# A change to a kernel

A Trainium2 kernel in raw Bass. Each change is traced through the code before it is run; then its result is given, and at the end why.

## The inputs

The reference program's inputs, by name, type and shape:

~~~text
L0_attn_u: float32 [4, 1024, 256]
L0_attn_Wq: float32 [256, 256]
L0_attn_bq: float32 [256]
L0_attn_Wk: float32 [256, 256]
L0_attn_bk: float32 [256]
L0_attn_Wv: float32 [256, 256]
L0_attn_bv: float32 [256]
L0_attn_ssm_k_kernel: float32 [256, 512]
L0_attn_ssm_k_D: float32 [256]
L0_attn_ssm_kernel: float32 [32, 512]
L0_attn_D: float32 [32]
L0_attn_Wo: float32 [256, 256]
L0_attn_bo: float32 [256]
L0_ffn_Wr: float32 [256, 8]
L0_ffn_W1: float32 [8, 256, 1024]
L0_ffn_W2: float32 [8, 1024, 256]
L0_c: float32 [4, 256]
L0_wmod: float32 [256, 1536]
~~~

## The kernel

This version passes the check below. Parts that the changes do not touch are left out, as marked.

~~~python
from contextlib import ExitStack, contextmanager
import numpy as np
import concourse.bass as bass
from concourse import mybir
ALU = mybir.AluOpType
ACT = mybir.ActivationFunctionType
AX = mybir.AxisListType
F32 = mybir.dt.float32
I32 = mybir.dt.int32
U32 = mybir.dt.uint32
F32R = mybir.dt.float32r
P = 128
B, L, D = 4, 1024, 256
TB = L // P
TILES = B * TB
DC = D // P
NJ = 8
HEADS = D // NJ
TAPS = 512
HALF = TAPS
FREQS = 2 * HALF
JT = FREQS // P
JR = JT // 2
JP = JT // 2
UNITS = 2 * B
COLS = D // 2
CT = HALF // P
# ... lines 28 to 30 left out
PAD = P + TAPS + P
# ... lines 32 to 49 left out
FIRST, PAIR, LAST = range(GROUPS), range(GROUPS, 3 * GROUPS), range(GROUPS, 2 * GROUPS)
PIECE = 512
PIECES = 2 * DC * F // PIECE
PIECES_OF = tuple(tuple(range(PIECES * g // GROUPS, PIECES * (g + 1) // GROUPS)) for g in range(GROUPS))
PIECES_OF_FIRST = ((),) + tuple(tuple(range(PIECES * g // (GROUPS - 1), PIECES * (g + 1) // (GROUPS - 1)))
# ... lines 55 to 59 left out
MODS = 6
SA, CA, GA, SB, CB, GB = range(MODS)
EPS = 1e-5
BANK = 512
ARENA = 27648
def constants():
    block, parity, sample = np.meshgrid(np.arange(CT // 2), np.arange(2), np.arange(P), indexing="ij")
# ... lines 67 to 89 left out
class Chain:
    def __init__(self, eng, sem):
        self.eng, self.sem, self.base, self.n = eng, sem, 0, 0
    def link(self, instruction):
        self.n += 1
        instruction.then_inc(self.sem, 1)
        self.eng.wait_ge(self.sem, self.base + self.n)
# ... lines 97 to 104 left out
def adaln_block(nc, u, w_qkv, b_all, k_taps, kD, ssm, sD, w_out, Wr, W1, W2, cT, wmod, K, out):
    with ExitStack() as ctx:
        def sb(name, shape, dt=F32):
            return ctx.enter_context(nc.sbuf_tensor(name, shape, dt))
        def sem(name):
            return ctx.enter_context(nc.semaphore(name))
        qkv = sb("qkv", [P, TILES, WIDE])
        qkv_at = nc.sbuf_base - 4 * TILES * WIDE
        arena = sb("arena", [P, ARENA])
# ... lines 114 to 116 left out
        ps = ctx.enter_context(nc.psum_tensor("ps", [P, 8, BANK], F32))
        def parts(name, start, shape):
            size = int(np.prod(shape[1:]))
            return parts_at(name, (start, start + size), shape)
        def parts_at(name, starts, shape):
            return [nc.alloc_sbuf_tensor_at(f"{name}_{part}", shape, F32R, offset=arena_at + 4 * start)
                    for start, part in zip(starts, ("high", "low"))]
        def region(start, size):
# ... lines 125 to 134 stand in the diff
        clamp_b = region(T0 + 3328, D)
        x_buf = [region(R1 + 2048 * i, 2048).rearrange("p (t d) -> p t d", t=TB) for i in range(2)]
        h_full = [region(T0 + BANK * i, BANK) for i in range(2)]
        hT_parts = [parts_at(f"hT{i}", (R2 + 2048 * i, (FT, IT)[i] + 2048), [P, DC, L]) for i in range(2)]
        wqkv_parts = [parts_at("wqkv0", (KK0, KK0 + 1536), [P, 3 * D]),
                      parts_at("wqkv1", (KK0 + 768, MA0), [P, 3 * D])]
        wqkvT = region(WQ0, 1536).rearrange("p (c n) -> p c n", c=DC)
        woT = region(WO0, 512).rearrange("p (c n) -> p c n", c=DC)
        bias = region(BI0, 1024)
        dft = region(FT, 2048).rearrange("p (c m) -> p c m", c=CT)
        idft = region(IT, 2048).rearrange("p (j t) -> p j t", j=JP)
# ... lines 146 to 148 left out
        folded_even, folded_odd_0, folded_odd_1 = (region(start, 2048).rearrange("p (j h e) -> p j h e", j=JP, h=2)
                                                   for start in (R2, R2 + 2048, IT + 2048))
        tmp = [region(T0 + 2048 * i, 2048).rearrange("p (j h e) -> p j h e", j=JR, h=2) for i in range(2)]
# ... lines 152 to 164 left out
        logits, _, top_v, top_f, first, second, routed, slot_t = (routing[:, a] for a in range(8))
# ... lines 166 to 187 left out
        lane_first = arena_r[:, IT:IT + 4096].rearrange("p (t n) -> p t n", n=P)
        lane_second = qkv_r[:, 16:32, 0:D].rearrange("p t (o n) -> p t o n", n=P)
        code_0 = arena_r[:, KK0:KK0 + TILES * BLOCKS].rearrange("p (t n) -> p t n", n=BLOCKS)
        code_of = [arena_r[:, start:start + TILES * REST].rearrange("p (t n) -> p t n", n=REST)
                   for start in (KK0 + TILES * BLOCKS, IT)]
        w_raw = [qkv[:, 16 * i:16 * i + 16, 0:D] for i in range(2)]
        w1_parts = [parts(f"w1_{i}", start, [P, DC * F]) for i, start in enumerate((R1, IT))]
        w2_parts = [arena_r[:, FT:FT + 4096].rearrange("p (a f d) -> p a f d", a=2, d=D),
                    qkv_r[:, 0:16, 2 * D:3 * D].rearrange("p (a f) d -> p a f d", a=2)]
        hid_parts = parts("hidden", KK0, [P, FC * BANK])
        xeT_parts = [[arena_r[:, R2 + 1024 * (2 * a + dc) + 256:R2 + 1024 * (2 * a + dc) + 768] for dc in range(DC)]
                     for a in range(2)]
        y_sb = [region(R2 + 1024 * i, D) for i in range(RING)]
        gate_rows, x_rows, prob_rows = (qkv[:, 16:16 + BLOCKS, lo:hi] for lo, hi in ((D, 2 * D), (2 * D, 3 * D), (3 * D, WIDE)))
        ident = sb("ident_sb", [P, P])
        group_ones = sb("group_ones_sb", [P, P])
# ... lines 204 to 209 stand in the diff
        modT = sb("modT", [P, 4, DC, B])
        stats = sb("stats", [P, TB, 6])
        mean_var = sb("mean_var", [P, TB, 2])
        std = sb("std", [P, TB])
        shift = sb("shift", [P, TB])
        wr_sb = sb("wr_sb", [P, DC, E])
        sD_sb = sb("sD_sb", [HEADS, 1])
        digit_int = sb("digit_int_sb", [P, 3 * BITS // 2 + 3], I32)
        digit_unit = sb("digit_unit_sb", [P, BITS // 2])
        reached = sb("reached", [P, 3])
        digit = sb("digit", [P, 1])
        expert_id = sb("expert_id_sb", [P, E])
        slot_base = sb("slot_base_sb", [P, 1])
        theta = sb("theta", [P, 1], I32)
        base = sb("base", [P, 3], I32)
        cand = sb("cand", [P, 3], I32)
        accepted = sb("accepted", [P, 1], I32)
        count = sb("count", [P, 3])
        need = sb("need", [P, 1])
        row_total = sb("row_total", [P, 1])
        before = sb("before", [P, 1])
        mod_dram = nc.dram_tensor("mod_scratch", [B, 4 * D], F32)
        ssm_dram = nc.dram_tensor("ssm_scratch", [HEADS, PAD], F32)
# ... lines 233 to 238 stand in the diff
        eps_set, exp_c, siluT_ready, modT_psum, modT_ready, mod_psum, mod_read, mod_ready, mod_out = (
            sem(n) for n in ("eps_set", "exp_c", "siluT_ready", "modT_psum", "modT_ready", "mod_psum", "mod_read",
                             "mod_ready", "mod_out"))
        ident_in, wo_in = sem("ident_in"), sem("wo_in")
        kkT_ready, kk_spec_psum, ssm_ready, ssm_out = (
            sem(n) for n in ("kkT_ready",
                             "kk_spec_psum", "ssm_ready", "ssm_out"))
        kk_copied = sem("kk_copied")
        x_in = [sem(f"x_in{i}") for i in range(2)]
        w_qkv_high, w_qkv_low, h_full_ready, hT_low = (
            sem(n) for n in ("w_qkv_high", "w_qkv_low", "h_full_ready", "hT_low"))
        var_ready, std_ready, x_shift_ready, h_ready, hT_psum, hT_high, qkv_psum, qkv_ready = (
            sem(n) for n in ("var_ready", "std_ready", "x_shift_ready", "h_ready", "hT_psum", "hT_high", "qkv_psum",
                             "qkv_ready"))
        spec_psum, spec_ready, parity_used, conv_psum, conv_ready, k_turned = (
            sem(n) for n in ("spec_psum", "spec_ready", "parity_used", "conv_psum", "conv_ready", "k_turned"))
        fold_ready = [sem(f"fold_ready{parity}") for parity in range(2)]
        toep_in = [sem(f"toep_in{i}") for i in range(2)]
        toep_high, toep_low, kv_ready, kv_high, kv_low, mix_psum, mix_read, mod_d_in = (
            sem(n) for n in ("toep_high", "toep_low", "kv_ready", "kv_high", "kv_low", "mix_psum", "mix_read", "mod_d_in"))
        x_again_in = [sem(f"x_again_in{i}") for i in range(2)]
        wo_ready, head_summed, yT_psum, yT_ready, attn_psum, x2_ready, var2_ready, std2_ready = (
            sem(n) for n in ("wo_ready", "head_summed", "yT_psum", "yT_ready", "attn_psum", "x2_ready",
                             "var2_ready", "std2_ready"))
        bo_ready, x_ready = sem("bo_ready"), sem("x_ready")
        shift_ready, norm2_ready, h2_psum, h2_ready, h2T_psum, h2T_ready, logit_psum, logit_ready = (
            sem(n) for n in ("shift_ready", "norm2_ready", "h2_psum", "h2_ready", "h2T_psum", "h2T_ready",
                             "logit_psum", "logit_ready"))
        centred, exp_done, gate_ready, gateT_psum, count_ready, count_psum, slots_ready, slotT_psum = (
            sem(n) for n in ("centred", "exp_done", "gate_ready", "gateT_psum", "count_ready",
                             "count_psum", "slots_ready", "slotT_psum"))
        w_high, w_low, xeT_high, xeT_low, hid_high, hid_low = (
            sem(n) for n in ("w_high", "w_low", "xeT_high", "xeT_low", "hid_high", "hid_low"))
        waited, table_in, gates_out, rows_out, x2_out = (
            sem(n) for n in ("waited", "table_in", "gates_out", "rows_out", "x2_out"))
        lanes_ready, codes_ready, code_psum, rest_copied, from_ready, to_ready = (
            sem(n) for n in ("lanes_ready", "codes_ready", "code_psum", "rest_copied", "from_ready", "to_ready"))
        w_in = [sem(f"w_in{i}") for i in range(2)]
        xe_in = [sem(f"xe_in{g}") for g in range(GROUPS)]
        xeT_psum, hid_psum, ye_psum, ye_part, ye_sum, ye_ready = (
            sem(n) for n in ("xeT_psum", "hid_psum", "ye_psum", "ye_part", "ye_sum", "ye_ready"))
        added = [sem(f"added{i}") for i in range(RING)]
        modT_ps = ps[:, 0, 0:4 * DC * B].rearrange("p (m c b) -> p m c b", m=4, c=DC)
# ... lines 282 to 287 left out
        u_tiles = u.rearrange("b (t p) d -> b p t d", p=P)
# ... lines 289 to 311 left out
        def spectral_product(dve, link, unit):
            def tt(o, a, b_, op):
                return nc.vector.tensor_tensor(o, a, b_, op)
            e = columns(unit)
            dve.wait_ge(spec_ready, JP * unit + JP + 4)
# ... lines 317 to 332 left out
            for parity, op in enumerate((ALU.add, ALU.subtract)):
                if unit >= 2 and parity == 0:
                    dve.wait_ge(conv_psum, CT * (unit - 2) + CT // 2)
                for part, v in enumerate((t0, s_im)):
                    j = part * JP // 2
                    last = tt(folded(unit, parity)[:, j:j + JP // 2], v[:, 0:JP // 2], v[:, JP // 2:JP], op)
                link(last)
                dve.sem_inc(fold_ready[parity], 1)
# ... lines 341 to 344 left out
            return w1_parts[q][part][:, PIECE * piece:PIECE * piece + PIECE].rearrange("p (s f) -> p s f", f=D)
        def raw_piece(q, piece):
            return w_raw[q][:, 2 * piece:2 * piece + 2]
        def at(pair, k):
            e, g = pair * 2 + k // GROUPS, k % GROUPS
            return e, g, pair * 2 * GROUPS + k, pair * 2 * BLOCKS + k // GROUPS * BLOCKS + FIRST_BLOCK[g], k // GROUPS * BLOCKS + FIRST_BLOCK[g]
        block = ctx.enter_context(nc.Block())
# ... lines 352 to 370 stand in the diff
                              (slot_base, "slot_base")):
                sp.dma_start(dst[:], K[name]).then_inc(consts_in, 16)
            sp.dma_start(wr_sb[:], Wr.rearrange("(c p) e -> p c e", p=P)).then_inc(consts_in, 16)
# ... lines 374 to 379 stand in the diff
            sp.wait_ge(mod_out, 16)
            sp.wait_ge(consts_in, 16 * 8)
            sp.wait_ge(idft_in, 16)
            stage_end(sp, 0)
            def load_toeplitz(h):
                shifted = bass.AP(ssm_dram, h * PAD, [[1, P], [1, TOEP]])
                sp.dma_start(toep_raw[h % 2], shifted).then_inc(toep_in[h % 2], 16)
            with sp.Fori(0, B) as b:
                for parity in range(2):
                    sp.wait_ge(conv_ready, 2 * CT * b + 2 * CT + (parity + 1) * CT // 2)
                    for half in range(2):
                        dst = tile_view[parity::2, half::2, bass.ds(b, 1), 2 * D:3 * D].rearrange("p t o n -> p t (o n)")
                        sp.dma_start(dst, k_stage[half * P // 2:(half + 1) * P // 2, parity::2]).then_inc(k_turned, 16)
# ... lines 393 to 397 left out
            for h in range(HEADS):
# ... lines 399 to 401 left out
                if h == 1:
                    sp.dma_start(woT, w_out.rearrange("(c p) n -> p c n", p=P)).then_inc(wo_in, 16)
                    for b in range(B):
                        sp.dma_start(mod_d[:, b].rearrange("p m d -> p (m d)"),
                                     mod_dram[b:b + 1, :].to_broadcast([P, 4 * D])).then_inc(mod_d_in, 16)
                if h == 3:
                    sp.wait_ge(mod_d_in, 16 * B)
                if 4 <= h < 4 + B:
                    sp.dma_start(row_tiles[h - 4, :, :, 0:D],
                                 mod_d[:, h - 4, 3:4, :].to_broadcast(ALL)).then_inc(gates_out, 16)
# ... lines 412 to 418 left out
            for b in range(2):
                sp.dma_start(x_again[b], u_tiles[b]).then_inc(x_again_in[b], 16)
            for b in range(B):
                sp.wait_ge(x2_ready, b + 1)
                if b + 2 < B:
                    sp.dma_start(x_again[b % 2], u_tiles[b + 2]).then_inc(x_again_in[b % 2], 16)
# ... lines 425 to 428 left out
            for b in range(B):
                if b == 0:
                    sp.wait_ge(attn_psum, B)
                    sp.dma_start(table, K["table"]).then_inc(table_in, 16)
# ... lines 433 to 441 left out
        def _(pool):
            chain = Chain(pool, chain_g)
            chain.link(nc.gpsimd.memset(ssm_pad[0:HEADS, :], 0.0))
            pool.dma_start(ssm_pad[0:HEADS, P:P + TAPS], ssm).then_inc(ssm_in, 16)
            pool.dma_start(sD_sb[:], sD.rearrange("(h o) -> h o", o=1)).then_inc(ssm_in, 16)
            pool.dma_start(kD_row[0:1, :], kD.rearrange("(o d) -> o d", o=1)).then_inc(kD_in, 16)
# ... lines 448 to 467 stand in the diff
                for s in range(2):
                    h = hh * 2 + s
                    pool.wait_ge(toep_high, h + 1)
                    nc.gpsimd.tensor_tensor(toep_parts[s][1][:], backwards(toep_raw[s]), toep_parts[s][0][:].bitcast(F32),
                                            ALU.subtract).then_inc(toep_low, 1)
                    for g in range(4):
                        pool.wait_ge(kv_high, 4 * h + g + 1)
                        quarter = slice(512 * g, 512 * g + 512)
                        nc.gpsimd.tensor_tensor(kv_parts[s][1][:, quarter], kv_flat[s][:, quarter],
                                                kv_parts[s][0][:, quarter].bitcast(F32), ALU.subtract).then_inc(kv_low, 1)
            def weights_low(e, pieces):
                q = e % 2
                for piece in pieces:
                    pool.wait_ge(w_high, PIECES * e + piece + 1)
                    nc.gpsimd.tensor_tensor(w_piece(q, 1, piece), raw_piece(q, piece), w_piece(q, 0, piece).bitcast(F32),
                                            ALU.subtract).then_inc(w_low, 1)
# ... lines 484 to 489 left out
            def add_rows(e, g):
                for j in range(FIRST_BLOCK[g], FIRST_BLOCK[g] + NB[g]):
# ... lines 492 to 496 left out
                    nc.gpsimd.indirect_dma_start(
                        out[:, :], bass.IndirectOffsetOnAxis(ap=to_row[:, column:column + 1], axis=0),
                        y_sb[column % RING], None, compute_op=ALU.add).then_inc(added[column % RING], 16)
# ... lines 500 to 515 left out
                        gather(e + 1, g)
            for i in range(RING):
                pool.wait_ge(added[i], 16 * len(range(i, LISTS, RING)))
        @block.scalar
        def _(act):
            def copy(dst, src):
                return nc.scalar.activation(dst, src, ACT.Copy)
# ... lines 523 to 555 stand in the diff
                    act.wait_ge(parity_used, unit - 1)
                for j in range(JP):
                    act.wait_ge(spec_psum, JP * unit + j + 1)
                    copy(parity_spec[:, 2 * j:2 * j + 2, :, columns(unit)],
                         ps[:, j].rearrange("p (o h e) -> p o h e", o=2, h=2)).then_inc(spec_ready, 1)
            def conv_out(unit):
                for i, c in enumerate(BY_PARITY):
                    act.wait_ge(conv_psum, CT * unit + i + 1)
                    if i == 0 and unit % 2 == 0:
                        act.wait_ge(k_turned, 32 * unit + 64)
                    copy(k_stage[:, c::CT, columns(unit)],
# ... lines 567 to 584 left out
            def y_turned(b):
                for g in range(4):
                    act.wait_ge(yT_psum, 4 * b + g + 1)
                    copy(yT[:, g // 2, (g % 2) * BANK:(g % 2 + 1) * BANK], ps[:, g % 2]).then_inc(yT_ready, 1)
            def normalize(b):
                act.wait_ge(var2_ready, b + 1)
                nc.scalar.activation(std[:], mean_var[:, :, 1], ACT.Sqrt, bias=eps[:]).then_inc(std2_ready, 1)
# ... lines 592 to 596 left out
            def h2_turned(b):
                for g in range(4):
                    dc = g // 2
                    act.wait_ge(h2T_psum, 4 * b + g + 1)
                    nc.scalar.activation(h2T[b][:, dc, (g % 2) * BANK:(g % 2 + 1) * BANK], ps[:, 2 + g % 2], ACT.Identity,
                                         scale=modT[:, 3, dc, b:b + 1], bias=modT[:, 1, dc, b:b + 1]).then_inc(h2T_ready, 1)
# ... lines 603 to 632 left out
            def turned(n):
                for dc in range(DC):
                    act.wait_ge(xeT_psum, n + 1)
                    copy(xeT_parts[0][dc], ps[:, 6 + dc]).then_inc(xeT_high, 1)
            def groups(pair, ks):
                for k in ks:
# ... lines 639 to 646 left out
                    if ks is not LAST:
                        kk = k // GROUPS + 1
                        pieces = (PIECES_OF_FIRST if ks is FIRST else PIECES_OF)[g]
# ... lines 650 to 665 left out
        def _(dve):
            chain = Chain(dve, chain_v)
            link = chain.link
            def tt(o, a, b_, op):
                return nc.vector.tensor_tensor(o, a, b_, op)
            def tile_stats(b, t):
                return nc.vector.bn_stats(stats[:, t, :], x_buf[b % 2][:, t, :])
            def row_stats(b):
                dve.wait_ge(x_in[b % 2], 16 * (b // 2 + 1))
                for t in range(TB):
                    last = tile_stats(b, t)
                link(last)
# ... lines 678 to 693 stand in the diff
                        dve.wait_ge(hT_low, 4 * b + g - 1)
                    nc.vector.tensor_scalar(h_full[g % 2], ps[:, g], modT[:, 2, dc, b:b + 1], modT[:, 0, dc, b:b + 1],
                                            ALU.mult, ALU.add).then_inc(h_full_ready, 1)
            def clamp(m):
                v = mod_row[0:B, m * D:(m + 1) * D]
                link(nc.vector.tensor_scalar(clamp_b[0:B, :], v, -1.0, None, ALU.mult))
                nc.vector.tensor_scalar(clamp_a[0:B, :], v, 0.0, 2.0, ALU.is_ge, ALU.mult)
                link(tt(clamp_b[0:B, :], clamp_b[0:B, :], v, ALU.max))
# ... lines 702 to 713 stand in the diff
                       ALU.add).then_inc(qkv_ready, 1)
                    if b + 2 < B:
                        if t == 0:
                            dve.wait_ge(x_in[b % 2], 16 * (b // 2 + 2))
# ... lines 718 to 723 stand in the diff
            dve.sem_inc(mix_read, 8)
            dve.sem_inc(mix_psum, 5)
            nc.vector.memset(eps[:], EPS).then_inc(eps_set, 1)
            dve.wait_ge(exp_c, 1)
# ... lines 728 to 746 stand in the diff
                if b + 2 < B:
                    finish_stats(b + 2)
            dve.sem_inc(mod_ready, 1)
            stage_end(dve, 0)
            for part in (real, imag):
                last = join_parities(kk_view, kk_parity_view, part, slice(0, D))
            link(last)
# ... lines 754 to 756 left out
            def products(h, s):
                for g in range(4):
                    tiles = slice(8 * g, 8 * g + 8)
                    k_i = qkv[:, tiles, bass.ds(h * NJ + 2 * D, NJ)].unsqueeze(2).to_broadcast([P, 8, NJ, NJ])
                    v_j = qkv[:, tiles, bass.ds(h * NJ + D, NJ)].unsqueeze(3).to_broadcast([P, 8, NJ, NJ])
                    tt(kv_buf[s][:, tiles], k_i, v_j, ALU.mult).then_inc(kv_ready, 1)
            def gate_and_sum(h, s):
                for g in range(4):
                    tiles = slice(8 * g, 8 * g + 8)
                    q_i = qkv[:, tiles, bass.ds(h * NJ, NJ)].unsqueeze(2).to_broadcast([P, 8, NJ, NJ])
                    dve.wait_ge(mix_psum, 4 * h + g + 6)
                    tt(qy[g], ps[:, 4 * s + g].rearrange("p (t j i) -> p t j i", t=8, i=NJ), q_i,
                       ALU.mult).then_inc(mix_read, 1)
                    dve.wait_ge(mix_read, 4 * h + g + 1 + 8)
                    dve.sem_inc(waited, 1)
                    nc.vector.tensor_reduce(qkv[:, tiles, bass.ds(h * NJ, NJ)],
                                            qy[g], AX.X, ALU.add).then_inc(head_summed, 1)
# ... lines 774 to 781 left out
            tt(bo_gated, bias[:, 3 * D:4 * D].unsqueeze(1).to_broadcast([P, B, D]), mod_d[:, :, 0, :], ALU.mult).then_inc(bo_ready, 1)
            gate_and_sum(HEADS - 2, 0)
            for b in range(B):
                tt(wo_gated[:, b], woT, mod_d[:, b, 0:1, :].to_broadcast([P, DC, D]), ALU.mult).then_inc(wo_ready, 1)
            gate_and_sum(HEADS - 1, 1)
            def add_bias(b):
                dve.wait_ge(bo_ready, 1)
                dve.wait_ge(x_again_in[b % 2], 16 * (b // 2 + 1))
                tt(x_again[b % 2], x_again[b % 2], bo_gated[:, b:b + 1, :].to_broadcast(ALL), ALU.add).then_inc(x_ready, 1)
            def residual(b):
# ... lines 792 to 794 left out
                tt(rows_of(b, D, 2 * D), att, x_again[b % 2], ALU.add).then_inc(x2_ready, 1)
# ... lines 796 to 807 left out
                nc.vector.scalar_tensor_tensor(shift[:], mean_var[:, :, 0], -1.0, std[:], ALU.mult, ALU.mult).then_inc(shift_ready, 1)
# ... lines 809 to 812 left out
            def centre_logits(b):
                row, greatest = of_row(logits, b), of_row(row_max, b)
                dve.wait_ge(logit_psum, b + 1)
                nc.vector.tensor_copy(row, ps[:, LOGIT_BANK[b], 0:TB * E].rearrange("p (t e) -> p t e", t=TB)).then_inc(logit_ready, 1)
                dve.wait_ge(logit_ready, b + 1)
                link(nc.vector.tensor_reduce(greatest, row, AX.X, ALU.max))
                tt(row, row, greatest.unsqueeze(2).to_broadcast(ROUTES), ALU.subtract).then_inc(centred, 1)
# ... lines 820 to 887 left out
            nc.vector.tensor_tensor_scan(scan, ones_l, is_eq, 0.0, ALU.mult, ALU.add).then_inc(count_ready, 1)
# ... lines 889 to 898 left out
            nc.vector.scalar_tensor_tensor(rank, scan, before[:], keep, ALU.add, ALU.mult).then_inc(slots_ready, 1)
# ... lines 900 to 912 left out
            def mark_codes(dst, r, lo, hi):
# ... lines 914 to 916 left out
                tt(dst, dst.bitcast(F32), code.unsqueeze(2).to_broadcast(shape), ALU.mult).then_inc(codes_ready, 1)
            def mark_lanes(r, c):
# ... lines 919 to 926 left out
                tt(dst, lanes, slots, ALU.is_equal).then_inc(lanes_ready, 1)
            def row_numbers(v, lo, hi):
# ... lines 929 to 931 left out
                nc.vector.scalar_tensor_tensor(from_row[:, lo:hi], v, float(HALF_ROWS), late, ALU.add, ALU.add).then_inc(from_ready, 1)
                link(tt(none, none, late, ALU.add))
                nc.vector.scalar_tensor_tensor(to_row[:, lo:hi], v, float(HALF_ROWS), none, ALU.add, ALU.add).then_inc(to_ready, 1)
            def weights_low(pieces):
                for piece in pieces:
                    dve.wait_ge(w_high, piece + 1)
                    tt(w_piece(0, 1, piece), raw_piece(0, piece), w_piece(0, 0, piece).bitcast(F32), ALU.subtract).then_inc(w_low, 1)
# ... lines 939 to 950 left out
            def turned(n):
                for dc in range(DC):
                    dve.wait_ge(xeT_high, DC * n + dc + 1)
                    tt(xeT_parts[1][dc], ps[:, 6 + dc], xeT_parts[0][dc].bitcast(F32), ALU.subtract).then_inc(xeT_low, 1)
# ... lines 955 to 961 left out
            def groups(pair, ks):
                for k in ks:
                    e, g, n, kb, local = at(pair, k)
                    width = NB[g] * P
                    for f in range(FC):
                        dve.wait_ge(hid_high, FC * n + f + 1)
                        nc.vector.scalar_tensor_tensor(hid_parts[1][:, BANK * f:BANK * f + width], ps[:, f % 4, 0:width], 0.0,
                                                       hid_parts[0][:, BANK * f:BANK * f + width].bitcast(F32),
                                                       ALU.max, ALU.subtract).then_inc(hid_low, 1)
# ... lines 971 to 974 left out
                    for t in range(NB[g]):
                        i, block = (local + t) % RING, FIRST_BLOCK[g] + t
                        dve.wait_ge(ye_part, kb + t + 1)
                        nc.vector.scalar_tensor_tensor(y_sb[i], ps[:, 4 + (local + t) % 2, 0:D], prob_rows[:, block, bass.ds(e, 1)],
                                                       y_sb[i], ALU.mult, ALU.add).then_inc(ye_sum, 1)
                        dve.wait_ge(ye_sum, kb + t + 1)
                        tt(y_sb[i], y_sb[i], gate_rows[:, block], ALU.mult).then_inc(ye_ready, 1)
                    if ks is FIRST and g == 0:
                        rest_of_rows()
            turned(0)
            groups(0, FIRST)
            with dve.Fori(0, PAIRS) as pair:
                groups(pair, PAIR)
            groups(PAIRS, LAST)
# ... lines 989 to 1010 stand in the diff
                    for t in range(4):
# ... lines 1012 to 1025 stand in the diff
                        for dc in range(DC):
                            for i, (a, x) in enumerate(PASSES):
# ... lines 1028 to 1052 stand in the diff
                b = unit // 2
                for j in range(JP):
                    pe.wait_ge(spec_ready, JP * unit + j + 1)
                    for parity in range(2):
                        for c in range(parity, CT, 2):
                            e = slice(2 * D + columns(unit).start, 2 * D + columns(unit).stop)
                            halves = tile_view[:, c::CT, b, e]
                            last = mm(ps[:, j, parity * D:(parity + 1) * D].rearrange("p (h e) -> p h e", h=2),
                                      dft[:, c, j * P:(j + 1) * P], halves, start=c == parity, stop=c == CT - 2 + parity)
                    last.then_inc(spec_psum, 1)
            def inverse(unit):
                for i, c in enumerate(BY_PARITY):
                    if i % 2 == 0:
                        pe.wait_ge(fold_ready[i // 2], unit + 1)
                    pe.wait_ge(conv_ready, CT * unit + i + 1)
                    for j in range(JP):
# ... lines 1069 to 1078 left out
            with pe.Fori(0, HEADS // 2) as hh:
                for s in range(2):
                    h = hh * 2 + s
                    pe.wait_ge(toep_low, h + 1)
                    for g in range(4):
# ... lines 1084 to 1086 left out
                        for o in range(OFFS):
                            lo = max(2 * g, o)
# ... lines 1089 to 1098 left out
            def y_transposes(b):
                for g in range(4):
# ... lines 1101 to 1105 left out
                    for t in range(4):
                        tb = (g % 2) * 4 + t
# ... lines 1108 to 1122 left out
            def h2_transposes(b):
# ... lines 1124 to 1126 left out
                for g in range(4):
                    if g >= 2:
                        pe.wait_ge(h2T_ready, 4 * b + g - 1)
                    for t in range(4):
                        tb = (g % 2) * 4 + t
# ... lines 1132 to 1166 left out
            for i in range(BITS // 2):
                pe.wait_ge(count_ready, i + 1)
                mm(ps[:, 1, 0:3], group_ones[:], count[:], start=True, stop=True).then_inc(count_psum, 1)
                rows_back(i + 1)
            pe.wait_ge(count_ready, BITS // 2 + 1)
            mm(ps[:, 1, 0:1], group_ones[:], count[:, 0:1], start=True, stop=True).then_inc(count_psum, 1)
            for n in (2, 3):
                pe.wait_ge(count_ready, BITS // 2 + n)
                mm(ps[:, 1, 0:1], group_before[:], row_total[:], start=True, stop=True).then_inc(count_psum, 1)
# ... lines 1176 to 1200 left out
            def groups(pair, ks):
                for k in ks:
# ... lines 1203 to 1206 left out
                    pe.wait_ge(xeT_low, DC * (n + 1))
# ... lines 1208 to 1276 left out
~~~

## The check

Each version is built for the chip and then run in the instruction-level simulator with its race detector on. The run must end, and the outputs must be finite and agree with the reference within bounds. A version can fail by a data race, a semaphore race, a deadlock, NaN or inf, wrong values, a read of memory that it has not written, or a refusal by the build. The simulator fills memory that was never written with NaN and refuses most reads of bytes that still belong to an earlier tile.

## Change 1, to the kernel above

~~~diff
--- before.py
+++ after.py
@@ -125,10 +125,12 @@
             return arena[:, start:start + size]
         R1, R2, FT, IT, KK0, WO0, WQ0, MA0, BI0, T0 = (
             0, 4096, 8192, 12288, 16384, 18432, 18944, 20480, 22528, 23552)
-        kkT = region(T0, 1024).rearrange("p (c e) -> p c e", c=CT)
+        idle = region(R2 + 2048, 512)
+        kkT = region(MA0 + PAD, 1024).rearrange("p (c e) -> p c e", c=CT)
         kk_parity = region(T0 + 1024, 2048)
-        wmod_sb = [region(start, MODS * D) for start in (FT + 2048, IT + 2048)]
-        ssm_pad = region(MA0, PAD)
+        wmod_a = region(T0 + 1024, DC * 2 * D).rearrange("p (c n) -> p c n", c=DC)
+        wmod_b = region(IT, DC * 4 * D).rearrange("p (c n) -> p c n", c=DC)
+        ssm_pad = region(T0 + 3072, PAD)
         mod_row = region(MA0 + PAD, 4 * D)
         kD_row = region(MA0 + PAD + 4 * D, D)
         clamp_a = region(T0 + 3072, D)
@@ -204,6 +206,7 @@
         group_before = sb("group_before_sb", [P, P])
         sign = sb("sign_sb", [P, 2])
         eps = sb("eps", [P, 1])
+        unread = sb("unread", [P, 1])
         c_sb = sb("c_sb", [P, DC, B])
         c_exp = sb("c_exp", [P, DC, B])
         siluT = sb("siluT", [P, DC, B])
@@ -233,6 +236,8 @@
         row_dram = nc.dram_tensor("row_scratch", [TOKENS, ROW], F32)
         stage_done = [sem(f"stage{k}_done") for k in range(8)]
         chain_v, chain_g = sem("vector_chain"), sem("gpsimd_chain")
+        idle_set, x_half_in, var_half, std_half, shift_half, h_half, wmod_late_in = (
+            sem(n) for n in ("idle_set", "x_half_in", "var_half", "std_half", "shift_half", "h_half", "wmod_late_in"))
         consts_in, c_in, w_qkv_in, kk_in, kD_in, ssm_in, wmod_in, bias_in, dft_in, idft_in = (
             sem(n) for n in ("consts_in", "c_in", "w_qkv_in", "kk_in", "kD_in", "ssm_in", "wmod_in",
                              "bias_in", "dft_in", "idft_in"))
@@ -352,19 +357,20 @@
         @block.sync
         def _(sp):
             sp.dma_start(c_sb[:], cT.rearrange("(c p) b -> p c b", p=P)).then_inc(c_in, 16)
-            for dc in range(DC):
-                sp.dma_start(wmod_sb[dc], wmod[dc * P:(dc + 1) * P, :]).then_inc(wmod_in, 16)
-            sp.dma_start(x_buf[0], u_tiles[0]).then_inc(x_in[0], 16)
+            sp.dma_start(x_buf[0][:, 0:TB // 2], u_tiles[0][:, 0:TB // 2]).then_inc(x_half_in, 16)
+            sp.dma_start(x_buf[0][:, TB // 2:TB], u_tiles[0][:, TB // 2:TB]).then_inc(x_in[0], 16)
+            wmod_rows = wmod.rearrange("(c p) n -> p c n", p=P)
+            sp.dma_start(wmod_a, wmod_rows[:, :, 0:2 * D]).then_inc(wmod_in, 16)
             sp.dma_start(ident[:], K["ident"]).then_inc(ident_in, 16)
+            sp.dma_start(wqkvT, w_qkv.rearrange("(c p) n -> p c n", p=P)).then_inc(w_qkv_in, 16)
+            sp.dma_start(x_buf[1], u_tiles[1]).then_inc(x_in[1], 16)
+            sp.dma_start(bias, b_all.to_broadcast([P, 4 * D])).then_inc(bias_in, 16)
             sp.dma_start(kkT.rearrange("p (c o) e -> p c (o e)", o=2),
                          k_taps.rearrange("(c p o) e -> p c (o e)", p=P, o=2)).then_inc(kk_in, 16)
             sp.dma_start(dft, K["dft"].rearrange("(c p) m -> p c m", p=P)).then_inc(dft_in, 16)
-            sp.dma_start(x_buf[1], u_tiles[1]).then_inc(x_in[1], 16)
-            sp.dma_start(wqkvT, w_qkv.rearrange("(c p) n -> p c n", p=P)).then_inc(w_qkv_in, 16)
-            sp.dma_start(bias, b_all.to_broadcast([P, 4 * D])).then_inc(bias_in, 16)
+            sp.dma_start(wmod_b, wmod_rows[:, :, 2 * D:MODS * D]).then_inc(wmod_late_in, 16)
             sp.wait_ge(ssm_ready, 2)
             sp.dma_start(ssm_dram[:, :], ssm_pad[0:HEADS, :]).then_inc(ssm_out, 16)
-            sp.dma_start(idft, K["idft"].rearrange("(j p) t -> p j t", p=P)).then_inc(idft_in, 16)
             for dst, name in ((sign, "sign"), (group_ones, "group_ones"),
                               (group_before, "group_before"), (digit_int, "digit_int"),
                               (digit_unit, "digit_unit"), (expert_id, "expert_id"),
@@ -374,6 +380,8 @@
             for b in range(2, B):
                 sp.wait_ge(hT_psum, 4 * (b - 1))
                 sp.dma_start(x_buf[b % 2], u_tiles[b]).then_inc(x_in[b % 2], 16)
+            sp.wait_ge(mod_psum, 2)
+            sp.dma_start(idft, K["idft"].rearrange("(j p) t -> p j t", p=P)).then_inc(idft_in, 16)
             sp.wait_ge(mod_ready, 1)
             sp.dma_start(mod_dram[:, :], mod_row[0:B, :]).then_inc(mod_out, 16)
             sp.wait_ge(ssm_out, 16)
@@ -448,20 +456,18 @@
             pool.wait_ge(ssm_in, 32)
             nc.gpsimd.tensor_tensor(ssm_pad[0:HEADS, TOEP - 1:TOEP], ssm_pad[0:HEADS, TOEP - 1:TOEP], sD_sb[:],
                                     ALU.add).then_inc(ssm_ready, 2)
-            pool.wait_ge(kk_in, 16)
-            pool.wait_ge(kD_in, 16)
-            nc.gpsimd.tensor_tensor(kkT[0:1, 0, :], kkT[0:1, 0, :], kD_row[0:1, :], ALU.add).then_inc(kkT_ready, 1)
-            for dc in range(DC):
-                pool.wait_ge(w_qkv_high, dc + 1)
-                if dc == 1:
-                    pool.wait_ge(ssm_out, 16)
-                nc.gpsimd.tensor_tensor(wqkv_parts[dc][1][:], wqkvT[:, dc], wqkv_parts[dc][0][:].bitcast(F32),
-                                        ALU.subtract).then_inc(w_qkv_low, 1)
+            pool.wait_ge(w_qkv_high, 1)
+            nc.gpsimd.tensor_tensor(wqkv_parts[0][1][:], wqkvT[:, 0], wqkv_parts[0][0][:].bitcast(F32),
+                                    ALU.subtract).then_inc(w_qkv_low, 1)
             for b in range(B):
                 for g in range(4):
                     high, low = (hT_parts[b % 2][a][:, g % 2, g // 2 * BANK:(g // 2 + 1) * BANK] for a in range(2))
                     pool.wait_ge(hT_high, 4 * b + g + 1)
                     nc.gpsimd.tensor_tensor(low, h_full[g % 2], high.bitcast(F32), ALU.subtract).then_inc(hT_low, 1)
+                    if b == 0 and g == 1:
+                        pool.wait_ge(kk_in, 16)
+                        pool.wait_ge(kD_in, 16)
+                        nc.gpsimd.tensor_tensor(kkT[0:1, 0, :], kkT[0:1, 0, :], kD_row[0:1, :], ALU.add).then_inc(kkT_ready, 1)
             stage_end(pool, 0)
             stage_end(pool, 1)
             with pool.Fori(0, HEADS // 2) as hh:
@@ -523,33 +529,45 @@
             act.wait_ge(c_in, 16)
             nc.scalar.activation(c_exp[:], c_sb[:], ACT.Exp, scale=-1.0).then_inc(exp_c, 1)
             act.wait_ge(eps_set, 1)
-            def normalize_x(b):
+            nc.scalar.activation(unread[:], eps[:], ACT.Sqrt)
+            def scaled_rows(b, tiles):
                 x = x_buf[b % 2]
-                act.wait_ge(var_ready, b + 1)
-                nc.scalar.activation(std[:], mean_var[:, :, 1], ACT.Sqrt, bias=eps[:]).then_inc(std_ready, 1)
-                act.wait_ge(x_shift_ready, b + 1)
-                for t in range(TB):
+                for t in tiles:
                     last = nc.scalar.activation(x[:, t, :], x[:, t, :], ACT.Identity,
                                                 scale=std[:, t:t + 1], bias=shift[:, t:t + 1])
-                last.then_inc(h_ready, 1)
-            def h_high(b):
-                for g in range(4):
+                return last
+            def normalize_x(b):
+                act.wait_ge(var_ready, b + 1)
+                first = TB // 2 if b == 0 else 0
+                nc.scalar.activation(std[:, first:TB], mean_var[:, first:TB, 1], ACT.Sqrt, bias=eps[:]).then_inc(std_ready, 1)
+                act.wait_ge(x_shift_ready, b + 1)
+                scaled_rows(b, range(first, TB)).then_inc(h_ready, 1)
+            def h_high(b, pieces=range(4)):
+                for g in pieces:
                     half, dc = g // 2, g % 2
                     act.wait_ge(h_full_ready, 4 * b + g + 1)
                     copy(hT_parts[b % 2][0][:, dc, half * BANK:(half + 1) * BANK], h_full[g % 2]).then_inc(hT_high, 1)
-            normalize_x(0)
+            act.wait_ge(var_half, 1)
+            nc.scalar.activation(std[:, 0:TB // 2], mean_var[:, 0:TB // 2, 1], ACT.Sqrt, bias=eps[:]).then_inc(std_half, 1)
+            act.wait_ge(shift_half, 1)
+            scaled_rows(0, range(TB // 2)).then_inc(h_half, 1)
             act.wait_ge(w_qkv_in, 16)
             for dc in range(DC):
                 copy(wqkv_parts[dc][0][:], wqkvT[:, dc]).then_inc(w_qkv_high, 1)
+            h_high(0, (0, 1))
+            normalize_x(0)
+            h_high(0, (2, 3))
+            normalize_x(1)
+            h_high(1)
+            normalize_x(2)
             for half in range(2):
                 act.wait_ge(kk_spec_psum, half + 1)
                 nc.scalar.activation(kk_parity[:, 1024 * half:1024 * half + 1024],
-                                     ps[:, 4 + 2 * half:6 + 2 * half].rearrange("p a n -> p (a n)"),
+                                     ps[:, 2 * half:2 * half + 2].rearrange("p a n -> p (a n)"),
                                      ACT.Copy, scale=1.0 / HALF).then_inc(kk_copied, 1)
-            for b in range(B):
-                h_high(b)
-                if b + 1 < B:
-                    normalize_x(b + 1)
+            h_high(2)
+            normalize_x(3)
+            h_high(3)
             stage_end(act, 0)
             def spec_out(unit):
                 if unit >= 2:
@@ -678,16 +696,32 @@
             def finish_stats(b):
                 if b >= 1:
                     dve.wait_ge(h_ready, b)
-                for t in range(TB):
+                first = TB // 2 if b == 0 else 0
+                for t in range(first, TB):
                     last = nc.vector.bn_aggr(mean_var[:, t, :], stats[:, t, :])
                 last.then_inc(var_ready, 1)
                 dve.wait_ge(std_ready, b + 1)
-                link(nc.vector.reciprocal(std[:], std[:]))
+                link(nc.vector.reciprocal(std[:, first:TB], std[:, first:TB]))
                 dve.wait_ge(var_ready, b + 1)
-                nc.vector.scalar_tensor_tensor(shift[:], mean_var[:, :, 0], -1.0, std[:], ALU.mult, ALU.mult).then_inc(x_shift_ready, 1)
+                nc.vector.scalar_tensor_tensor(shift[:, first:TB], mean_var[:, first:TB, 0], -1.0, std[:, first:TB],
+                                               ALU.mult, ALU.mult).then_inc(x_shift_ready, 1)
                 dve.wait_ge(x_shift_ready, b + 1)
-            def h_rows(b):
-                for g in range(4):
+            def first_half_stats():
+                dve.wait_ge(x_half_in, 16)
+                for t in range(TB // 2):
+                    last = tile_stats(0, t)
+                link(last)
+                for t in range(TB // 2):
+                    last = nc.vector.bn_aggr(mean_var[:, t, :], stats[:, t, :])
+                last.then_inc(var_half, 1)
+                dve.wait_ge(std_half, 1)
+                link(nc.vector.reciprocal(std[:, 0:TB // 2], std[:, 0:TB // 2]))
+                dve.wait_ge(var_half, 1)
+                nc.vector.scalar_tensor_tensor(shift[:, 0:TB // 2], mean_var[:, 0:TB // 2, 0], -1.0, std[:, 0:TB // 2],
+                                               ALU.mult, ALU.mult).then_inc(shift_half, 1)
+                dve.wait_ge(shift_half, 1)
+            def h_rows(b, pieces=range(4)):
+                for g in pieces:
                     dc = g % 2
                     dve.wait_ge(hT_psum, 4 * b + g + 1)
                     if 4 * b + g >= 2:
@@ -702,12 +736,28 @@
                 nc.vector.tensor_scalar_max(clamp_b[0:B, :], clamp_b[0:B, :], 0.25)
                 link(nc.vector.tensor_scalar_add(clamp_a[0:B, :], clamp_a[0:B, :], -1.0))
                 link(tt(v, clamp_a[0:B, :], clamp_b[0:B, :], ALU.mult))
+            def late_modulation():
+                dve.wait_ge(modT_psum, 2)
+                nc.vector.tensor_copy(modT[:, 1], modT_ps[:, 1]).then_inc(modT_ready, 1)
+                nc.vector.tensor_scalar_add(modT[:, 3], modT_ps[:, 3], 1.0).then_inc(modT_ready, 1)
+                dve.wait_ge(mod_psum, 2)
+                nc.vector.tensor_copy(mod_row[0:B, :], ps[0:B, 1:3].rearrange("p a n -> p (a n)")).then_inc(mod_read, 1)
+                dve.wait_ge(mod_read, 1)
+                dve.wait_ge(ssm_out, 16)
+                v = mod_row[0:B, 2 * D:3 * D]
+                link(nc.vector.tensor_scalar_add(v, v, 1.0))
             def qkv_out(b):
                 for t in range(TB):
                     if t == TB // 4 and b >= 2:
                         clamp((GA - 2, GB - 2)[b - 2])
                     if t == TB // 2 and b + 1 < B:
                         h_rows(b + 1)
+                    if b == 0 and t == 1:
+                        h_rows(0, (2, 3))
+                    if b == 0 and t == 2:
+                        finish_stats(1)
+                    if b == 2 and t == 1:
+                        late_modulation()
                     dve.wait_ge(qkv_psum, TB * b + t + 1)
                     bank = 4 + 2 * (t % 2)
                     tt(qkv[:, t * B + b, 0:3 * D], ps[:, bank:bank + 2].rearrange("p a n -> p (a n)")[:, 0:3 * D], bias[:, 0:3 * D],
@@ -718,6 +768,7 @@
                         last = tile_stats(b + 2, t)
                 if b + 2 < B:
                     link(last)
+            nc.vector.memset(idle, 0.0).then_inc(idle_set, 1)
             dve.sem_inc(spec_ready, 4)
             dve.sem_inc(k_turned, 64)
             dve.sem_inc(conv_ready, CT)
@@ -728,19 +779,20 @@
             link(nc.vector.tensor_scalar_add(c_exp[:], c_exp[:], 1.0))
             link(nc.vector.reciprocal(c_exp[:], c_exp[:]))
             tt(siluT[:], c_sb[:], c_exp[:], ALU.mult).then_inc(siluT_ready, 1)
-            row_stats(0)
+            first_half_stats()
+            dve.wait_ge(x_in[0], 16)
+            for t in range(TB // 2, TB):
+                last = tile_stats(0, t)
+            link(last)
+            dve.wait_ge(modT_psum, 1)
+            nc.vector.tensor_copy(modT[:, 0], modT_ps[:, 0]).then_inc(modT_ready, 1)
+            nc.vector.tensor_scalar_add(modT[:, 2], modT_ps[:, 2], 1.0).then_inc(modT_ready, 1)
+            dve.wait_ge(modT_ready, 2)
+            h_rows(0, (0, 1))
+            dve.wait_ge(w_qkv_high, 2)
+            tt(wqkv_parts[1][1][:], wqkvT[:, 1], wqkv_parts[1][0][:].bitcast(F32), ALU.subtract).then_inc(w_qkv_low, 1)
             finish_stats(0)
-            dve.wait_ge(modT_psum, 1)
-            nc.vector.tensor_copy(modT[:, 0:2], modT_ps[:, 0:2]).then_inc(modT_ready, 1)
-            nc.vector.tensor_scalar_add(modT[:, 2:4], modT_ps[:, 2:4], 1.0).then_inc(modT_ready, 1)
-            dve.wait_ge(mod_psum, 2)
-            nc.vector.tensor_copy(mod_row[0:B, :], ps[0:B, 1:3].rearrange("p a n -> p (a n)")).then_inc(mod_read, 1)
-            dve.wait_ge(mod_read, 1)
             row_stats(1)
-            h_rows(0)
-            finish_stats(1)
-            v = mod_row[0:B, 2 * D:3 * D]
-            link(nc.vector.tensor_scalar_add(v, v, 1.0))
             dve.wait_ge(bias_in, 16)
             for b in range(B):
                 qkv_out(b)
@@ -989,22 +1041,51 @@
         @block.tensor
         def _(pe):
             mm, transpose = nc.tensor.matmul, nc.tensor.transpose
+            pe.wait_ge(idle_set, 1)
+            for _ in range(5):
+                mm(ps[:, 7, :], idle[:, 0:P], idle, start=True, stop=True)
             pe.wait_ge(siluT_ready, 1)
-            pe.wait_ge(wmod_in, 32)
-            for i, m in enumerate((SA, SB, CA, CB)):
+            pe.wait_ge(wmod_in, 16)
+            def modulation_columns(i, w, lo):
                 for dc in range(DC):
                     for c in range(DC):
-                        last = mm(modT_ps[:, i, dc], wmod_sb[c][:, m * D + dc * P:m * D + (dc + 1) * P], siluT[:, c, :],
+                        last = mm(modT_ps[:, i, dc], w[:, c, lo + dc * P:lo + (dc + 1) * P], siluT[:, c, :],
                                   start=c == 0, stop=c == DC - 1)
-            last.then_inc(modT_psum, 1)
-            for a in range(2):
-                for c in range(DC):
-                    last = mm(ps[0:B, 1 + a, :], siluT[:, c, :], wmod_sb[c][:, (1 + a) * BANK:(2 + a) * BANK],
-                              start=c == 0, stop=c == DC - 1)
-                last.then_inc(mod_psum, 1)
-            def h_transposes(b):
-                pe.wait_ge(h_ready, b + 1)
-                for g in range(4):
+                return last
+            modulation_columns(0, wmod_a, SA * D)
+            modulation_columns(2, wmod_a, CA * D).then_inc(modT_psum, 1)
+            def late_modulation():
+                pe.wait_ge(wmod_late_in, 16)
+                pe.wait_ge(h_full_ready, 12)
+                modulation_columns(1, wmod_b, (SB - GA) * D)
+                modulation_columns(3, wmod_b, (CB - GA) * D).then_inc(modT_psum, 1)
+                for a in range(2):
+                    for c in range(DC):
+                        last = mm(ps[0:B, 1 + a, :], siluT[:, c, :], wmod_b[:, c, a * BANK:(a + 1) * BANK],
+                                  start=c == 0, stop=c == DC - 1)
+                    last.then_inc(mod_psum, 1)
+            def taps_spectrum():
+                pe.wait_ge(dft_in, 16)
+                pe.wait_ge(kkT_ready, 1)
+                pe.wait_ge(h_full_ready, 8)
+                for j in range(JP):
+                    for parity in range(2):
+                        for c in range(parity, CT, 2):
+                            last = mm(ps[:, j, parity * D:(parity + 1) * D], dft[:, c, j * P:(j + 1) * P], kkT[:, c, :],
+                                      start=c == parity, stop=c == CT - 2 + parity)
+                    if j % 2:
+                        last.then_inc(kk_spec_psum, 1)
+            def h_transposes(b, pieces=range(4)):
+                if b == 0 and 0 in pieces:
+                    pe.wait_ge(h_half, 1)
+                else:
+                    pe.wait_ge(h_ready, b + 1)
+                if b == 2:
+                    pe.wait_ge(kk_copied, 2)
+                if b == 3:
+                    pe.wait_ge(modT_ready, 4)
+                    pe.wait_ge(mod_read, 1)
+                for g in pieces:
                     half, dc = g // 2, g % 2
                     if b >= 1:
                         pe.wait_ge(h_full_ready, 4 * (b - 1) + g + 1)
@@ -1012,14 +1093,12 @@
                         last = transpose(ps[:, g, t * P:(t + 1) * P],
                                          x_buf[b % 2][:, half * 4 + t, dc * P:(dc + 1) * P], ident[:])
                     last.then_inc(hT_psum, 1)
-            def qkv_products(b, half):
-                pe.wait_ge(hT_low, 4 * b + 2 * half + 2)
-                for tb in range(half * TB // 2, (half + 1) * TB // 2):
+            def qkv_products(b, tiles):
+                pe.wait_ge(hT_low, 4 * b + 2 * (tiles[0] // (TB // 2)) + 2)
+                for tb in tiles:
                     bank = 4 + 2 * (tb % 2)
                     if b >= 1 or tb >= 2:
                         pe.wait_ge(qkv_ready, TB * b + tb - 1)
-                    elif b == 0:
-                        pe.wait_ge(kk_copied, tb + 1)
                     in_order = slice(tb * P, (tb + 1) * P)
                     every_other = slice(tb // 2 * 2 * P + tb % 2, tb // 2 * 2 * P + 2 * P, 2)
                     for lo, hi, times in ((0, 512, in_order), (512, 768, every_other)):
@@ -1028,25 +1107,24 @@
                                 last = mm(ps[:, bank + lo // BANK, 0:hi - lo], hT_parts[b % 2][a][:, dc, times],
                                           wqkv_parts[dc][x][:, lo:hi], start=dc == 0 and i == 0, stop=dc == DC - 1 and i == 2)
                     last.then_inc(qkv_psum, 1)
-            pe.wait_ge(dft_in, 16)
-            pe.wait_ge(kkT_ready, 1)
-            for j in range(JP):
-                for parity in range(2):
-                    for c in range(parity, CT, 2):
-                        last = mm(ps[:, 4 + j, parity * D:(parity + 1) * D], dft[:, c, j * P:(j + 1) * P], kkT[:, c, :],
-                                  start=c == parity, stop=c == CT - 2 + parity)
-                if j % 2:
-                    last.then_inc(kk_spec_psum, 1)
             pe.wait_ge(ident_in, 16)
             pe.wait_ge(modT_ready, 2)
-            pe.wait_ge(mod_read, 1)
-            h_transposes(0)
+            h_transposes(0, (0, 1))
             pe.wait_ge(w_qkv_low, 2)
             for b in range(B):
-                qkv_products(b, 0)
+                if b == 0:
+                    qkv_products(0, range(1))
+                    h_transposes(0, (2, 3))
+                    qkv_products(0, range(1, TB // 2))
+                else:
+                    qkv_products(b, range(TB // 2))
                 if b + 1 < B:
                     h_transposes(b + 1)
-                qkv_products(b, 1)
+                qkv_products(b, range(TB // 2, TB))
+                if b == 0:
+                    taps_spectrum()
+                if b == 1:
+                    late_modulation()
             stage_end(pe, 0)
             pe.wait_ge(idft_in, 16)
             def forward(unit):
~~~

### Trace

1. Hunks in order.
- Arena map: `idle` at 6144..6656, `kkT` to 21248..22272 (the words of `mod_row`), `wmod_a` 24576..25600, `wmod_b` 12288..14336, `ssm_pad` 26624..27392.
- New tensor `unread` and seven semaphores.
- Sync: batch 0 loads in halves (`x_half_in`, `x_in[0]`), wmod in two column blocks, `idft` after `mod_psum` 2.
- Pool: `wqkv_parts[1]` low leaves it; the `kkT` row add moves after `hT_low` 2.
- Scalar: first half of batch 0 normalised early; taps copy reads banks 0..3.
- Vector: `finish_stats` split for batch 0; `first_half_stats`, `late_modulation`; `h_rows(0, (2, 3))` and `finish_stats(1)` move inside `qkv_out(0)`.
- Tensor: five matmuls into bank 7, split modulation, `taps_spectrum` and late modulation inside the batch loop.

2. Does `idle` clash with `hT_parts[1]` high (6144..8192)? That is written by `h_high(1)` after `h_full_ready` 5, which follows `hT_psum` 5, which the PE raises after its five idle matmuls. The Trainium skill states that MATMULs complete in program order. The memset increments `idle_set`, and the PE waits for it. Bank 7 is next written by `qkv_products` on the same engine with `start`. Closed.

3. Does `mod_row` overwrite `kkT` too early? DVE writes `mod_row` after `mod_psum` 2; on the PE those matmuls follow `taps_spectrum`, the only printed reader besides Pool's row add, and that add precedes `kkT_ready`. `wmod_a` lies under `kk_parity`; its ACT writes wait on `kk_spec_psum`, later on the PE than the two modulation blocks. `idft` over `wmod_b` waits on `mod_psum` 2, raised by its last reader. `clamp_a` and `clamp_b` lie in `ssm_pad`; `late_modulation` at b=2, t=1 waits `ssm_out` 16 before the clamp at t=2. `wqkv_parts[1]` low at 20480..21248 no longer meets `ssm_pad`, so its dropped wait is not missed.

4. Do the PSUM banks stay apart?
- `modT_ps` is bank 0; the transposes into it wait `modT_ready` 2.
- `taps_spectrum` writes banks 0..3 after `h_full_ready` 8, when DVE has read batch 1.
- `h_transposes(2)` waits `kk_copied` 2.
- Late modulation writes banks 0..2 after `h_full_ready` 12, and `h_transposes(3)` waits `modT_ready` 4 and `mod_read` 1.
Every pair is ordered.

5. Is there a cycle in the first trips? DVE: `first_half_stats` needs `std_half`, which ACT gives first; then `modT_psum` 1, `h_rows(0,(0,1))` with `hT_psum` 1 and 2, `w_qkv_high` 2, `finish_stats(0)`. ACT reaches `normalize_x(0)` after `h_full_ready` 2, so `std_ready` 1 comes. PE: `w_qkv_low` reaches 2 (one from Pool, one from DVE), tile 0 gives `qkv_psum` 1, then transposes 2 and 3 wait `h_ready` 1 and bring `hT_psum` to 4. No cycle here.

6. DVE at b=0, t=0 waits `x_in[0]` at 16*(0+2)=32. The counts: second half of batch 0 gives 16, `u_tiles[2]` gives 32. Sync issues the latter after `hT_psum` 4, which by step 5 does not depend on DVE passing t=0. At t=1, `h_rows(0,(2,3))` needs `hT_low` 1 and 2, already due. At t=2, `finish_stats(1)` needs `h_ready` 1 and `std_ready` 2; ACT gives the latter after `h_full_ready` 4. The middle trip b=1 waits `x_in[1]` 32, freed by `hT_psum` 8. At b=2, t=1, `modT_psum` 2 is raised by the PE after its b=1 products. At b=3 nothing new is waited on. It does not hang.

7. What does the moved `finish_stats(1)` read? It runs `nc.vector.bn_aggr(mean_var[:, t, :], stats[:, t, :])` for t=0..7. `stats` is one `[P, TB, 6]` buffer with no batch index. `row_stats(1)` fills all eight slots before `qkv_out(0)`. Within `qkv_out(0)`, every trip ends with `last = tile_stats(b + 2, t)` under `if b + 2 < B`, and that writes `stats[:, t, :]`. The line numbers 714 to 718 are contiguous, so no guard is hidden there.

8. Run by hand. t=0: output of tile 0, then `tile_stats(2, 0)` overwrites slot 0 from `x_buf[0]`, which holds batch 2. t=1: `h_rows`, output, then `tile_stats(2, 1)` overwrites slot 1. t=2: the new line `finish_stats(1)` aggregates slots 0..7. Slots 0 and 1 hold batch 2; slots 2..7 hold batch 1. In the earlier order `finish_stats(1)` stood before the loop. So 256 tokens of batch 1 would be normalised by another batch's mean and variance.

9. Is that read ordered after those writes at all? `tile_stats` returns an instruction with no increment inside the loop; `link(last)` comes only after t=7. Between `tile_stats(2, 1)` and `bn_aggr` of slot 1 DVE waits only `h_ready` 1, from ACT, and that does not depend on `tile_stats(2, 1)`. For slot 0, the later DVE instructions before t=2 increment `h_full_ready` and `qkv_ready`. The `hT_low` waits, 1 and 2, were met by pieces 0 and 1, which came before `tile_stats(2, 0)`. The wait for `qkv_psum` 2 is met by the PE's tile 1, which needs no `qkv_ready` (its first such wait is at tb=2). Nothing carries completion of these writes back to DVE.

10. The Trainium skill states that the DRAIN does not make a same-engine read-after-write on VectorE safe and that a semaphore is needed. So `bn_aggr` of slots 0 and 1 reads bytes of `tile_stats(2, 0)` and `(2, 1)` that no wait orders. The kernel elsewhere links each such pair, as `row_stats` does.

11. Remaining places: `scaled_rows` on tiles 0..3 uses `std` and `shift` after `shift_half`; the second half uses other columns. `finish_stats(1)` rewrites them after `h_ready` 1, later on ACT than both. `late_modulation` links its add, and sync sends `mod_row` after `mod_ready`. The new operands are fp32, or F32R for the output `wqkv_parts[1][1]`, in SBUF or PSUM on DVE, ACT and PE; Pool touches no PSUM.

12. Weighing: one moved call gives two faults. The unordered DVE read-after-write on `stats[:, 0:2]` occurs on every schedule and is met at the `bn_aggr` itself. The wrong mean and variance for tiles 0 and 1 of batch 1 would only appear in the outputs, as finite errors. The forecast is a data race reported first, with wrong values as the alternative if same-engine pairs are treated as ordered.

Verdict before the run: it fails with a data race (chance of passing: 4 in 100).

### Result

The version failed with a data race.

~~~text
RaceCondition: Single-core race (core 0)
READ(stats) without proper synchronization with prior op WRITE(stats) which is DVE instruction #40, but this READ is only synchronized with DVE instructions through #38.
Prior Instruction I-2335 : DVE BNStats wait:S[x_in0]>=32 out=[dt.float32@stats_set:[[48, 128], [1, 6]]] in=[dt.float32@arena_set:[[27648, 128], [1, 256]]] 
Current Instruction I-2346 : DVE BNStatsAggregate wait:S[h_ready]>=1 out=[dt.float32@mean_var_set:[[16, 128], [1, 2]]] in=[dt.float32@stats_set:[[48, 128], [1, 6]]] 
~~~

## Trying a fix

Steps 7 to 10 found this fault. I-2335, DVE instruction #40 with `S[x_in0]>=32`, is `tile_stats(2, 0)`; I-2346, waiting `S[h_ready]>=1`, is the first `bn_aggr` of `finish_stats(1)`, ordered only through #38. A link alone would leave batch 2's statistics there.

~~~diff
--- before.py
+++ after.py
@@ -763,8 +763,10 @@
                     tt(qkv[:, t * B + b, 0:3 * D], ps[:, bank:bank + 2].rearrange("p a n -> p (a n)")[:, 0:3 * D], bias[:, 0:3 * D],
                        ALU.add).then_inc(qkv_ready, 1)
-                    if b + 2 < B:
-                        if t == 0:
+                    opening = 2 if b == 0 else 0
+                    if b + 2 < B and t >= opening:
+                        if t == opening:
                             dve.wait_ge(x_in[b % 2], 16 * (b // 2 + 2))
-                        last = tile_stats(b + 2, t)
+                        for tile in range(0 if t == opening else t, t + 1):
+                            last = tile_stats(b + 2, tile)
                 if b + 2 < B:
                     link(last)
~~~

For b=0, batch 2's statistics now begin at t=2, behind `finish_stats(1)`, whose wait for `var_ready` 2 covers every `bn_aggr` read; slots 0 to 2 are then filled together and 3 to 7 one per trip, so all eight are written before `link(last)`. The load's wait only moves later, and the PE's first tiles do not need it. The remaining risk is a second fault in the rearranged stage 0 that the first one hid. Chance of passing: 85 in 100.

The patched version passed the check.

The run confirms the forecast in the simulator; the patched version was not run on a chip. The patch cures the fault: `finish_stats(1)` gets batch 1's values in all eight slots, rather than a mere wait on the wrong ones. It gives up gathering batch 2's statistics at t=0 and t=1; the moved call stays at t=2. The run tests the moved load wait and the grouped trip only together. The printed code shows no second place to mend.

## Why change 1 failed

The rule comes from the message and the VectorE page of the Trainium skill: the DRAIN alone does not make a same-engine read-after-write safe, and a semaphore does. Before the change `finish_stats(1)` stood ahead of the loop, after the linked writes of `row_stats(1)`, so no batch 2 write came between.

Chip behaviour was not run: a read of the new bytes would give batch 2 statistics to batch 1, while a stale read would return the batch 1 bytes that were wanted.

The trace in hindsight. The forecast was right. Steps 7 to 9 decided it, and the message bears out the `h_ready` wait that step 9 named. Step 10 overstates the skill page, which says that one intervening DVE op also removed the stale read in its measurement; the race detector still asks for the wait, so the forecast stands. Step 8's count holds: slots 0 and 1 are two tiles of 128 tokens, 256 in all. The second fault, wrong mean and variance for those tokens, is not shown by the run; the patched version lacks it, since batch 2 writes begin at t=2, after `finish_stats(1)`. The closures in steps 2 to 6 are supported by the patched version passing, in the simulator only; its lines are unchanged there except that the `x_in[0]` wait of step 6 moves from t=0 to t=2 in trip b=0. Step 3 spoke of the only printed reader of `kkT`, so it rested partly on what is printed.

To carry over. When a call that reads a shared buffer is moved later, into a loop or past other code, list what is written to the buffer before the new position. Check that the bytes then hold the values that the call wants, and that something orders their writes before the read.
